# A change to a kernel

A Trainium2 kernel in raw Bass. Each change is traced through the code before it is run; then its result is given, and at the end why.

## The inputs

From the reference program:

~~~python
kernel_name = 'mk_adj_preln_d4_adj_r2_645b92'
~~~

The reference program's inputs, by name, type and shape:

~~~text
x: float32 [64, 128, 128]
adj: float32 [64, 128, 128]
L0_gnn_pool_p: float32 [128]
L0_gnn_W_ih: float32 [384, 128]
L0_gnn_W_hh: float32 [384, 128]
L0_gnn_b_ih: float32 [384]
L0_gnn_b_hh: float32 [384]
L0_gnn_W0: float32 [1, 128, 128]
L1_gnn_W_ioux: float32 [256, 128]
L1_gnn_b_ioux: float32 [256]
L1_gnn_W_iouh: float32 [256, 128]
L1_gnn_b_iouh: float32 [256]
L1_gnn_W_coux: float32 [128, 128]
L1_gnn_b_coux: float32 [128]
L1_gnn_W_couh: float32 [128, 128]
L1_gnn_b_couh: float32 [128]
L2_gnn_eps: float32 [1]
L2_gnn_W1: float32 [128, 256]
L2_gnn_b1: float32 [256]
L2_gnn_W2: float32 [256, 128]
L2_gnn_b2: float32 [128]
L3_gnn_W_rel: float32 [128, 128]
L3_gnn_b_rel: float32 [128]
L3_gnn_W_root: float32 [128, 128]
L3_gnn_ln_gamma: float32 [128]
L3_gnn_ln_beta: float32 [128]
~~~

## The kernel

This version passes the check below. Parts that the changes do not touch are left out, as marked.

~~~python
from contextlib import ExitStack
import concourse.bass as bass
from concourse import mybir
F32 = mybir.dt.float32
BF16 = mybir.dt.bfloat16
ALU = mybir.AluOpType
ACT = mybir.ActivationFunctionType
AX_X = mybir.AxisListType.X
P = 128
# ... lines 10 to 16 stand in the diff
        return
    eng.wait_ge(sem, count)
def pipeline(eng, total, steps):
    last = max(lag for lag, _ in steps)
    def one(s, su, q):
        for lag, step in steps:
            if q is None:
                t = s - lag
                if 0 <= t < total:
                    step(t, t // UN, t % UN)
            else:
                step(q * UN + (su - lag), q + (su - lag) // UN, (su - lag) % UN)
    for s in range(PRO):
        one(s, 0, None)
    with eng.Fori(PRO // UN, total // UN) as q:
        for su in range(UN):
# ... lines 33 to 38 stand in the diff
    return tile[:, bass.ds(t, 1), :].rearrange("p a d -> p (a d)")
def rows(tensor, t):
    if isinstance(t, int):
        return tensor[t, :, :]
    return tensor[bass.ds(t, 1), :, :].rearrange("a n m -> n (a m)")
def part(tile, t, c):
    if isinstance(t, int):
        return tile[:, t, c, :]
    return tile[:, bass.ds(t, 1), c, :].rearrange("p a d -> p (a d)")
def graph_layers(nc, d, out):
    x, adj = d["x"], d["adj"]
    T, N, D = x.shape
# ... lines 51 to 57 left out
    with ExitStack() as ctx:
        def sb(name, shape):
            return ctx.enter_context(nc.sbuf_tensor(name, shape, F32))
        def sem(name):
            return ctx.enter_context(nc.semaphore(name))
        banks = [ctx.enter_context(nc.psum_tensor(f"bank{i}", [P, 512], F32)) for i in range(8)]
        ident = sb("ident", [P, P])
# ... lines 65 to 72 stand in the diff
        w2 = sb("w2", [P, 2, P])
        wrr = sb("wrr", [P, 2, P])
        p_bc = sb("p_bc", [P, P])
# ... lines 76 to 78 left out
        bcol = sb("bcol", [P, 16])
        bias = sb("bias", [P, 8])
# ... lines 81 to 86 stand in the diff
        hb_f = sb("hb_f", [P, T, 3 * D // 2])
        adjb = adjb_f[:, :, :].bitcast(BF16).rearrange("p t (c n) -> p t c n", c=3)
        hb = hb_f[:, :, :].bitcast(BF16).rearrange("p t (c n) -> p t c n", c=3)
        x_res = hb_f[:, :, 0:D]
        h_t = sb("h_t", [P, N, T])
# ... lines 92 to 105 stand in the diff
        dsum = sb("dsum", [P, UN, 4])
        cnt = sb("cnt", [P, UN, 4])
# ... lines 108 to 110 left out
        z_s = sb("z_s", [P, P])
# ... lines 112 to 115 left out
        omz_s = sb("omz_s", [P, P])
        m_s = sb("m_s", [P, P])
# ... lines 118 to 125 stand in the diff
        s_xload = [sem("x_head_loaded"), sem("x_rest_loaded")]
        s_wt_ps = sem("w_turned")
# ... lines 128 to 130 left out
        s_rpn = sem("pool_norm_ready")
        s_alone = sem("lone_wait")
        adj_in = [sem(f"adj_in{i}") for i in range(UN)]
        at_out = [sem(f"at_out{i}") for i in range(UN)]
        s_anout = [sem(f"adjn_stored{i}") for i in range(UN)]
        x1_out = [sem(f"x1_stored{i}") for i in range(UN)]
# ... lines 137 to 145 stand in the diff
        xa_ps, xa_sb = sem("xa_product"), sem("xa_copied")
        r_ps, z_ps, n_ps = sem("r_gate_sum"), sem("z_gate_sum"), sem("n_gate_sum")
        r_done, z_done, n_done = sem("r_ready"), sem("z_ready"), sem("n_ready")
        hn_done, pre_done, zo_done, m_done, w_ready, omz_done = (sem("hn_scaled"), sem("n_input_ready"), sem("zw_ready"),
# ... lines 150 to 152 left out
        a1_done, ra_done, a2_done, split_done = (sem("adj_part1"), sem("adj_rest"), sem("adj_part2"),
# ... lines 154 to 160 stand in the diff
        def alone(eng):
            eng.sem_inc(s_alone, 1)
# ... lines 163 to 202 left out
        def slots(width=1):
            first = taken[0]
            taken[0] += UN * width
# ... lines 206 to 216 stand in the diff
        ac_ld = [sem(f"ac_ld{i}") for i in range(UN)]
        o_st = [sem(f"o_st{i}") for i in range(UN)]
        q_x2, q_ae = sem("x2_ready"), sem("adj_eps_ready")
        q_st = [sem(f"q_st{i}") for i in range(3)]
# ... lines 221 to 232 stand in the diff
        NW = 26
        block = ctx.enter_context(nc.Block())
        @block.sync
        def _(sp):
            sp.dma_start(x_res[:, 0:PRO, :], x[0:PRO, :, :].rearrange("t n d -> n t d")).then_inc(s_xload[0], 16)
            loads = [0]
            def w(dst, src):
                sp.dma_start(dst, src).then_inc(s_wload, 16)
# ... lines 241 to 260 left out
            assert loads[0] == NW - 2, loads
# ... lines 262 to 267 stand in the diff
            def store_at(t, q, u):
                need(sp, at_sb, t + 1)
                dst = rows(at_scr, t)
                sp.dma_start(dst, pa_s[:, u, 1, :]).then_inc(at_out[u], 16)
            def store_adjn(t, q, u):
                need(sp, adjn_done, t + 1)
                dst = rows(an_scr, t)
                sp.dma_start(dst, an_s[:, u, :]).then_inc(s_anout[u], 16)
# ... lines 276 to 282 stand in the diff
            for m in range(NBLK):
                sp.dma_start(coef[:, m, :, :], piece[:, m, :, :]).then_inc(s_coef, 16)
            for g in range(NG):
                for k in range(BLK):
                    src = bass.AP(an_scr.tensor, g * GB * N * N + k * N + BLK,
                                  [[N * N, GB], [BLK * N + BLK, NBLK - 1], [1, BLK]])
                    sp.dma_start(next_r[k * GB:(k + 1) * GB, :, g, :], src).then_inc(s_coef, 16)
            for m in range(NBLK):
                sp.wait_ge(s_hts, m + 1)
# ... lines 292 to 299 left out
            def load_ae(t, q, u):
# ... lines 301 to 303 left out
            def load_x(t, q, u):
# ... lines 305 to 307 left out
            def load_ac(t, q, u):
                need(sp, q_cvp, t - UN + 1)
                src = rows(at_scr, t)
                sp.dma_start(ac_in[:, u, :], src).then_inc(ac_ld[u], 16)
            def store_out(t, q, u):
                need(sp, q_o, t + 1)
                dst = rows(out, t)
                sp.dma_start(dst, o_s[:, u, :]).then_inc(o_st[u], 16)
            for u in range(UN):
                sp.wait_ge(at_out[u], 16 * (T // UN))
                sp.wait_ge(x1_out[u], 16 * (T // UN))
# ... lines 319 to 325 stand in the diff
        def _(pool):
            g = nc.gpsimd
            g.memset(mhalf[:, :], -0.5).then_inc(s_const, 1)
            g.memset(epsc[:, :], LN_EPS).then_inc(s_const, 1)
# ... lines 330 to 339 left out
            for k in range(BLK):
                pool.wait_ge(s_const, 8 + k)
# ... lines 342 to 354 stand in the diff
                    need(pool, done, t + 1)
                    if not isinstance(t, int):
                        alone(pool)
# ... lines 358 to 368 stand in the diff
                need(pool, s_xp, m + 1)
                if isinstance(m, int):
                    row = next_r[:, m, :, :]
                else:
                    row = next_r[:, bass.ds(m, 1), :, :].rearrange("p a g i -> p (a g) i")
                    alone(pool)
# ... lines 375 to 396 left out
            def adj_eps(t, q, u):
                need(pool, q_agp, t - UN + 1)
                need(pool, in_ld[u], 48 * (q + 1))
                g.tensor_tensor(ae_s[:, u, :], ae_in[:, u, :], eye_eps[:, :], ALU.add).then_inc(q_ae, 1)
            def x2b(t, q, u):
                need(pool, q_x2, t + 1)
                if not isinstance(t, int):
                    alone(pool)
                g.tensor_tensor(at(x_res, t), x2_s[:, u, :], b2_bc[:, :], ALU.add).then_inc(q_x2b, 1)
            def x3h(t, q, u):
                need(pool, q_h3, t + 1)
                if not isinstance(t, int):
                    alone(pool)
# ... lines 410 to 416 stand in the diff
            a.preload_act_table_set("sigmoid_and_others")
            for c in range(4):
                n = min(4, 13 - 4 * c)
                act.wait_ge(s_wt_ps, c + 1)
                a.activation(w_t[:, 4 * c:4 * c + n, :], banks[c][:, 0:n * P], ACT.Copy).then_inc(s_wt_sb, 1)
            a.activation(bcol[:, :], banks[3][:, P:P + 16], ACT.Copy).then_inc(s_wt_sb, 1)
            act.wait_ge(s_wt_sb, 5)
            a.activation(w_s[:, 0, :], w_t[:, W_0, :], ACT.Copy).then_inc(w_ready, 1)
            act.wait_ge(s_bias, 1)
            act.wait_ge(s_rpn, 1)
            def sig_r(t, q, u):
                need(act, r_ps, t + 1)
                need(act, hn_done, t)
                a.activation(r_s[:, :], bR[:, (u % 2) * P:(u % 2 + 1) * P], ACT.Sigmoid, bias=bias[:, 0:1]).then_inc(r_done, 1)
# ... lines 431 to 439 stand in the diff
                a.activation(n_s[:, :], pre_s[:, :], ACT.Tanh, bias=bcol[:, 2:3]).then_inc(n_done, 1)
            def copy_at(t, q, u):
                need(act, at_out[u], 16 * q)
# ... lines 443 to 452 stand in the diff
                a.activation(th[:, u, :], score[:, u, :], ACT.Tanh, scale=rpn[:, 0:1]).then_inc(th_done, 1)
            def copy_xa(t, q, u):
                need(act, out_ps, t - UN + 1)
                need(act, xa_ps, t + 1)
                a.activation(xa_s[:, u, :], bXA[:, 0:2 * P], ACT.Copy).then_inc(xa_sb, 1)
            def copy_wn(t, q, u):
                need(act, out_ps, t - 1)
# ... lines 460 to 473 stand in the diff
                    alone(act)
                a.activation(part(adjb, t, 0), an_s[:, u, :], ACT.Copy).then_inc(a1_done, 1)
            def split_a2(t, q, u):
                need(act, ra_done, t + 1)
                if not isinstance(t, int):
                    alone(act)
                a.activation(part(adjb, t, 1), ra_s[:, u, :], ACT.Copy).then_inc(a2_done, 1)
            def split_h2(t, q, u):
# ... lines 482 to 484 left out
                a.activation(part(hb, t, 1), rh_s[:, u, :], ACT.Copy).then_inc(h2_done, 1)
            def copy_ht(t, q, u):
                need(act, wt_ps, min(t + 4, T) if isinstance(t, int) else t + 4)
                need(act, ht_ps, t + 1)
                if isinstance(t, int):
                    dst = h_t[:, :, t:t + 1]
                else:
# ... lines 492 to 500 stand in the diff
                if isinstance(m, int):
# ... lines 502 to 504 left out
                a.activation(ab_s[:, piece * GB:(piece + 1) * GB, :, :].rearrange("p t c i -> p (t c) i"), src,
                             ACT.Copy).then_inc(s_ab, 1)
            act.wait_ge(split_done, T)
            for piece in range(NG):
                next_adj(0, piece)
            def nodes(m, is_last):
                for k in range(BLK):
                    n = m * BLK + k
                    col = slice(k * T, (k + 1) * T)
# ... lines 514 to 523 left out
                    if k == 0 and not (isinstance(m, int) and m == 0):
                        need(act, s_hr, m)
                        a.activation(hntb[:, :, 1, :], hrest[:, :, :], ACT.Copy).then_inc(s_h2, 1)
                need(act, s_hscr, 16 * NG * m)
                need(act, s_htp, m + 1)
                a.activation(hnt_s[:, :, :], bW[:, :], ACT.Copy).then_inc(s_hts, 1)
                if not is_last:
                    need(act, s_hrow, 16 * NG * m)
                    need(act, s_hts, m + 1)
                    a.activation(hntb[:, :, 0, :], hnt_s[:, :, :], ACT.Copy).then_inc(s_h1, 1)
            nodes(0, False)
            with act.Fori(1, NBLK - 1) as m:
                nodes(m, False)
# ... lines 537 to 544 stand in the diff
                a.activation(agg_s[:, u, :], (banks[0], banks[7])[u % 2][:, 0:P], ACT.Copy).then_inc(q_ags, 1)
            def hidden(t, q, u):
# ... lines 547 to 550 left out
                for c in range(2):
                    a.activation(hid_s[:, u // 2, c, :], banks[1][:, 2 * c * P:2 * (c + 1) * P], ACT.Relu,
                                 bias=bcol[:, 12 + c:13 + c]).then_inc(q_his, 1)
# ... lines 554 to 561 stand in the diff
                a.activation(g3_s[:, u, :], banks[3][:, 0:P], ACT.Identity, bias=bcol[:, 15:16],
                             scale=bcol[:, 14:15]).then_inc(q_g3, 1)
            def copy_y1(t, q, u):
# ... lines 565 to 571 stand in the diff
            dve.wait_ge(s_wload, 16 * (NW - 2))
            v.scalar_tensor_tensor(out=junk[:, 0, :], in0=p_bc[:, :], scalar=1.0, in1=p_bc[:, :], op0=ALU.mult,
                                   op1=ALU.mult, accum_out=pn2[:, :]).then_inc(s_setp, 1)
            dve.wait_ge(s_wt_sb, 5)
            v.tensor_tensor(bias[:, 0:2], bcol[:, 0:2], bcol[:, 3:5], ALU.add)
            v.tensor_tensor(bias[:, 2:4], bcol[:, 6:8], bcol[:, 8:10], ALU.add)
            v.tensor_tensor(bias[:, 4:5], bcol[:, 10:11], bcol[:, 11:12], ALU.add)
# ... lines 579 to 586 stand in the diff
                    v.bn_stats(st[:, u, :], src(t, u)).then_inc(st_sem, 1)
                return step
            def aggregate(st, mv, st_sem, mv_sem):
                def step(t, q, u):
                    need(dve, st_sem, t + 1)
                    if not isinstance(t, int):
                        alone(dve)
# ... lines 594 to 607 stand in the diff
                    dve.wait_ge(s_xload[0 if t < PRO else 1], 16)
# ... lines 609 to 626 stand in the diff
                need(dve, sb_ps, t + 1)
                v.tensor_scalar(junk[:, 1, :], bSB[:, 0:P], score[:, u, :], 0.0, ALU.is_gt, ALU.add,
                                accum_out=cnt[:, u, 0:1])
                v.scalar_tensor_tensor(out=junk[:, 2, :], in0=bSB[:, 0:P], scalar=score[:, u, :], in1=below[:, :],
                                       op0=ALU.is_equal, op1=ALU.mult, accum_out=cnt[:, u, 1:2]).then_inc(rk, 1)
            def scale_adj(t, q, u):
                need(dve, s_anout[u], 16 * q)
                need(dve, split_done, t - UN + 1)
                v.tensor_tensor(an_s[:, u, :], adj_s[:, u, :], bSB[:, P:2 * P], ALU.mult).then_inc(adjn_done, 1)
            def rank2(t, q, u):
                need(dve, rk, t * 2 + 1)
                v.tensor_tensor(cnt[:, u, 2:3], cnt[:, u, 0:1], cnt[:, u, 1:2], ALU.add).then_inc(rk, 1)
            def rank3(t, q, u):
# ... lines 640 to 642 left out
                v.tensor_scalar(pa_s[:, u, 0, :], iota[:, :], cnt[:, u, 2:3], th[:, u, :], ALU.is_equal,
                                ALU.mult).then_inc(pick_done, 1)
            def gate_n(t, q, u):
                need(dve, n_ps, t + 1)
                need(dve, r_done, t + 1)
                v.scalar_tensor_tensor(out=hn_s[:, :], in0=bN[:, 2 * P + (u % 2) * P:3 * P + (u % 2) * P],
                                       scalar=bcol[:, 5:6], in1=r_s[:, :],
                                       op0=ALU.add, op1=ALU.mult).then_inc(hn_done, 1)
            def gate_n2(t, q, u):
                need(dve, hn_done, t + 1)
                v.tensor_tensor(pre_s[:, :], hn_s[:, :], bN[:, (u % 2) * P:(u % 2 + 1) * P],
                                ALU.add).then_inc(pre_done, 1)
# ... lines 655 to 660 stand in the diff
                v.tensor_tensor(m_s[:, :], omz_s[:, :], n_s[:, :], ALU.mult).then_inc(m_done, 1)
            def new_w2(t, q, u):
                need(dve, zo_done, t + 1)
                need(dve, wt_ps, t - 1)
                need(dve, m_done, t + 1)
                v.tensor_tensor(w_s[:, (u + 1) % 2, :], m_s[:, :], zw_s[:, :], ALU.add).then_inc(w_ready, 1)
            def x1(t, q, u):
                need(dve, out_ps, t + 1)
                v.tensor_tensor(at(x_res, t), at(x_res, t), bO[:, 0:P], ALU.add).then_inc(x1_done, 1)
            def stats_b(t, q, u):
                need(dve, x1_done, t + 1)
# ... lines 672 to 687 stand in the diff
            def nodes(m, is_last):
                VS = 80
                done = [0]
                def count(ins):
                    done[0] += 1
# ... lines 693 to 700 left out
                for k in range(BLK):
# ... lines 702 to 723 left out
                    if k < BLK - 1:
                        rest = BLK - 1 - k
                        bank = (bSB, bXA)[k % 2]
# ... lines 727 to 755 left out
                while done[0] < VS:
                    dve.sem_inc(s_v, VS - done[0])
                    done[0] = VS
# ... lines 759 to 761 left out
            nodes(NBLK - 1, True)
            dve.wait_ge(s_xp, NBLK)
            def x2(t, q, u):
# ... lines 765 to 775 stand in the diff
                need(dve, q_w2p, t + 1)
                v.tensor_tensor(x3_s[:, u, :], at(x_res, t), (banks[2], banks[6])[u % 2][:, 0:P],
                                ALU.add).then_inc(q_x3, 1)
            def spread3(i, src, ready):
                def step(t, q, u):
                    need(dve, ready, t + 1)
                    v.bn_stats(st3[:, i, u, :], src[:, u, :]).then_inc(q_st[i], 1)
# ... lines 783 to 798 stand in the diff
            def finish_b(t, q, u):
                need(dve, o_st[u], 16 * q)
                need(dve, q_x3h, t + 1)
# ... lines 802 to 810 stand in the diff
            pe.wait_ge(s_wload, 16 * (NW - 2))
# ... lines 812 to 818 left out
            def add(out_, l, r, start=False):
                return mm(out_, l, r, start=start, stop=True, skip_group_check=True)
            def turn_adj(t, q, u):
                need(pe, at_sb, t)
                need(pe, adj_in[u], 16 * (q + 1))
                turn(bAT[:, 0:P], adj_s[:, u, :], ident[:, :]).then_inc(at_ps, 1)
# ... lines 825 to 831 stand in the diff
                need(pe, xa_sb, t)
                need(pe, hA, t + 1)
                need(pe, at_sb, t + 1)
                need(pe, pick_done, t + 1)
                mm(bXA[:, 0:2 * P], h_a[:, u, :], pa_s[:, u, :, :].rearrange("p c n -> p (c n)"),
                   start=True, stop=True).then_inc(xa_ps, 1)
            def gru_in(t, q, u):
                if u % 2 == 0:
# ... lines 840 to 846 stand in the diff
                need(pe, w_ready, t + 1)
                c = (u % 2) * P
                add(bR[:, c:c + P], w_t[:, W_HH, :], w_s[:, u % 2, :]).then_inc(r_ps, 1)
                add(bN[:, 2 * P + c:3 * P + c], w_t[:, W_HH + 2, :], w_s[:, u % 2, :]).then_inc(n_ps, 1)
                add(bZ[:, c:c + P], w_t[:, W_HH + 1, :], w_s[:, u % 2, :]).then_inc(z_ps, 1)
            def turn_w(t, q, u):
# ... lines 853 to 856 left out
            def layer0(t, q, u):
# ... lines 858 to 860 left out
            def turn_h(t, q, u):
                need(pe, ht_sb, t)
# ... lines 863 to 870 stand in the diff
                    for i, (c, e) in enumerate(TERMS):
                        if b % GB == 0 and i == 0:
                            need(pe, s_ab, m * NG + b // GB + 1)
                        ins = add(bAT[:, b * BLK:(b + 1) * BLK], hb[:, b, c, :], ab_s[:, b, e, :], b == 0 and i == 0)
# ... lines 875 to 883 left out
            def spread_row(m, k):
# ... lines 885 to 892 left out
                bank = (bSB, bXA)[k % 2]
# ... lines 894 to 907 left out
            def nodes(m, is_last):
                share = [0, 0, 10, 11, 11, 11, 11, 10]
                b0 = 0
                for k in range(BLK):
                    n = m * BLK + k
                    col = slice(k * T, (k + 1) * T)
# ... lines 914 to 962 left out
            def aggregate(t, q, u):
                need(pe, q_ags, t - 1)
                need(pe, q_h2, t + 1)
                need(pe, q_ae, t + 1)
                mm((banks[0], banks[7])[u % 2][:, 0:P], h2_s[:, u, :], ae_s[:, u, :], start=True,
                   stop=True).then_inc(q_agp, 1)
            def mlp_in(t, q, u):
# ... lines 970 to 973 left out
                two = agg_s[:, u - 1:u + 1, :].rearrange("p a n -> p (a n)")
                mm(banks[1][:, 0:2 * P], w1[:, 0, :], two, start=True, stop=True)
                mm(banks[1][:, 2 * P:4 * P], w1[:, 1, :], two, start=True, stop=True).then_inc(q_hip, 1)
            def mlp_out(t, q, u):
                need(pe, q_x3, t - 1)
                need(pe, q_his, 4 * q + 2 * (u // 2) + 2)
                bank = (banks[2], banks[6])[u % 2]
                col = slice((u % 2) * P, (u % 2 + 1) * P)
                mm(bank[:, 0:P], hid_s[:, u // 2, 0, col], w2[:, 0, :], start=True, stop=False)
                mm(bank[:, 0:P], hid_s[:, u // 2, 1, col], w2[:, 1, :], start=False, stop=True).then_inc(q_w2p, 1)
            def turn_n3(t, q, u):
                need(pe, q_g3, t)
                need(pe, q_n3, t + 1)
                turn(banks[3][:, 0:P], n3_s[:, u, :], ident[:, :]).then_inc(q_n3p, 1)
            def rel_root(t, q, u):
                need(pe, q_cb, t - 1)
                need(pe, q_g3, t + 1)
                add(banks[4 + u % 2][:, 0:2 * P], g3_s[:, u, :], wrr[:, :, :].rearrange("p c n -> p (c n)"),
                    True).then_inc(q_y1p, 1)
            def conv(t, q, u):
# ... lines 994 to 1000 stand in the diff
        'L3_gnn_W_rel', 'L3_gnn_b_rel', 'L3_gnn_W_root', 'L3_gnn_ln_gamma', 'L3_gnn_ln_beta']
# ... lines 1002 to 1016 left out
~~~

## The check

Each version is built for the chip and then run in the instruction-level simulator with its race detector on. The run must end, and the outputs must be finite and agree with the reference within bounds. A version can fail by a data race, a semaphore race, a deadlock, NaN or inf, wrong values, a read of memory that it has not written, or a refusal by the build. The simulator fills memory that was never written with NaN and refuses most reads of bytes that still belong to an earlier tile.

## Change 1, to the kernel above

~~~diff
--- before.py
+++ after.py
@@ -10,7 +10,7 @@
 UN = 4
 BLK = 8
 GB = P // BLK
-PRO = 16
+PRO = 20
 LN_EPS = 1e-5
 def need(eng, sem, count):
     if isinstance(count, int) and count <= 0:
@@ -33,6 +33,8 @@
             one(None, su, q)
     for s in range(total, total + last):
         one(s, 0, None)
+def pairs(q, u):
+    return q * 2 + u // 2 + 1
 def at(tile, t):
     if isinstance(t, int):
         return tile[:, t, :]
@@ -65,8 +67,8 @@
         below = sb("below", [P, P])
         iota = sb("iota", [P, P])
         diag16 = sb("diag16", [P, GB])
-        mhalf = sb("mhalf", [P, 1])
-        epsc = sb("epsc", [P, 1])
+        mhalf = sb("mhalf", [P, 2])
+        epsc = sb("epsc", [P, 2])
         w_nat = sb("w_nat", [P, 13, P])
         w_t = sb("w_t", [P, 13, P])
         w1 = sb("w1", [P, 2, P])
@@ -81,6 +83,7 @@
         eps1 = sb("eps1", [P, 1])
         eye_eps = sb("eye_eps", [P, P])
         junk = sb("junk", [P, 3, P])
+        junk_a = sb("junk_a", [P, P])
         pn2 = sb("pn2", [P, 1])
         rpn = sb("rpn", [P, 1])
         adjb_f = sb("adjb_f", [P, T, 3 * N // 2])
@@ -92,14 +95,13 @@
         coef = sb("coef", [T, NBLK, BLK, BLK])
         next_r = sb("next_r", [P, NBLK - 1, NG, BLK])
         adj_s = sb("adj_s", [P, UN, N])
-        pa_s = sb("pa_s", [P, UN, 2, P])
+        slots1 = sb("slots1", [P, UN, 4, P])
+        pa_s = slots1[:, :, 0:2, :]
         an_s = sb("an_s", [P, UN, N])
-        ra_s = sb("ra_s", [P, UN, N])
-        rh_s = sb("rh_s", [P, UN, D])
+        ra_s, rh_s = slots1[:, :, 2, :], slots1[:, :, 3, :]
         st_a = sb("st_a", [P, UN, 6])
         mv_a = sb("mv_a", [P, UN, 2])
-        rs_a = sb("rs_a", [P, UN, 2])
-        xn_a = sb("xn_a", [P, UN, D])
+        rs_a = sb("rs_a", [P, UN, 3])
         h_a = sb("h_a", [P, UN, D])
         score = sb("score", [P, UN, 1])
         th = sb("th", [P, UN, 1])
@@ -118,8 +120,7 @@
         wn_s = sb("wn_s", [P, 2, P])
         st_b = sb("st_b", [P, UN, 6])
         mv_b = sb("mv_b", [P, UN, 2])
-        rs_b = sb("rs_b", [P, UN, 2])
-        xn_b = sb("xn_b", [P, 2, D])
+        rs_b = sb("rs_b", [P, UN, 3])
         h_b = sb("h_b", [P, UN, D])
         s_const = sem("const_ready")
         s_wload = sem("weights_loaded")
@@ -137,9 +138,9 @@
         s_coef = sem("coef_loaded")
         at_ps, at_sb = sem("at_turned"), sem("at_copied")
         stA, mvA, rsA0, rsA = sem("stats_a"), sem("mean_var_a"), sem("var_eps_a"), sem("rstd_a")
-        xnA, hA = sem("normed_a"), sem("h_a_ready")
+        nmA, hA = sem("mean_rstd_a"), sem("h_a_ready")
         sc_done, th_done = sem("score_ready"), sem("tanh_score_ready")
-        dv = sem("row_sum_steps")
+        sum_done, dv = sem("row_sum_ready"), sem("row_sum_steps")
         sb_ps = sem("score_dinv_spread")
         rk, pick_done = sem("rank_steps"), sem("pick_ready")
         adjn_done = sem("adjn_ready")
@@ -154,7 +155,7 @@
                                                  sem("adj_part3"))
         h1_done, rh_done, h2_done = sem("h_part1"), sem("h_rest"), sem("h_part2")
         stB, mvB, rsB0, rsB = sem("stats_b"), sem("mean_var_b"), sem("var_eps_b"), sem("rstd_b")
-        xnB, hB, hnat = sem("normed_b"), sem("h_b_ready"), sem("h_part3")
+        nmB, hB, hnat = sem("mean_rstd_b"), sem("h_b_ready"), sem("h_part3")
         ht_ps, ht_sb = sem("h_b_turned"), sem("h_t_ready")
         bR, bZ, bN, bAT, bSB, bXA, bW, bO = banks
         W_IH, W_HH, W_0, W_IX, W_IH1, W_CX, W_CH = 0, 3, 6, 7, 9, 11, 12
@@ -206,11 +207,11 @@
             return slot_space[:, first * P:taken[0] * P].rearrange("p (u n) -> p u n", u=UN)
         st3 = sb("st3", [P, 3, UN, 6])
         mv3 = sb("mv3", [P, 3, UN, 2])
-        rs3 = sb("rs3", [P, 3, UN, 2])
+        rs3 = sb("rs3", [P, 3, UN, 3])
         ae_in, ac_in, ae_s = slots(), slots(), slots()
-        x2_s, xn2, h2_s, agg_s, hid_s = slots(), slots(), slots(), slots(), slots(2)
+        x2_s, h2_s, agg_s, hid_s = slots(), slots(), slots(), slots(2)
         hid_s = hid_s.rearrange("p (a c) n -> p a c n", c=2)
-        x3_s, xn3, h3_s, n3_s, g3_s = slots(), slots(), slots(), slots(), slots()
+        x3_s, h3_s, n3_s, g3_s = slots(), slots(), slots(), slots()
         h_in = slots()
         y1_s, cb_s, o_s = slots(), slots(), h_t[:, 0:2 * UN, :].rearrange("p (u c) n -> p u (c n)", u=UN)
         in_ld = [sem(f"graph_in{i}") for i in range(UN)]
@@ -221,12 +222,13 @@
         q_mv = [sem(f"q_mv{i}") for i in range(3)]
         q_ve = [sem(f"q_ve{i}") for i in range(3)]
         q_rs = [sem(f"q_rs{i}") for i in range(3)]
-        q_xn2, q_h2 = sem("xn2_ready"), sem("h2_ready")
+        q_nm = [sem(f"q_nm{i}") for i in range(3)]
+        q_h2 = sem("h2_ready")
         q_x2b = sem("x2b_ready")
         q_agp, q_ags = sem("agg_product"), sem("agg_copied")
         q_hip, q_his = sem("hidden_product"), sem("hidden_ready")
         q_w2p, q_x3 = sem("w2_product"), sem("x3_ready")
-        q_xn3, q_h3, q_x3h, q_n3 = sem("xn3_ready"), sem("h3_ready"), sem("x3h_ready"), sem("n3_ready")
+        q_h3, q_x3h, q_n3 = sem("h3_ready"), sem("x3h_ready"), sem("n3_ready")
         q_n3p, q_g3 = sem("n3_turned"), sem("g3_ready")
         q_y1p, q_y1, q_cvp = sem("y1_product"), sem("y1_copied"), sem("conv_product")
         q_cb, q_o = sem("conv_biased"), sem("out_ready")
@@ -262,6 +264,7 @@
             sp.dma_start(x_res[:, PRO:T, :], x[PRO:T, :, :].rearrange("t n d -> n t d")).then_inc(s_xload[1], 16)
             def load_adj(t, q, u):
                 need(sp, at_ps, t - UN + 1)
+                need(sp, sum_done, t - UN + 1)
                 need(sp, adjn_done, t - UN + 1)
                 src = rows(adj, t)
                 sp.dma_start(adj_s[:, u, :], src).then_inc(adj_in[u], 16)
@@ -276,7 +279,7 @@
             def store_x1(t, q, u):
                 need(sp, x1_done, t + 1)
                 sp.dma_start(rows(x1_scr, t), at(x_res, t)).then_inc(x1_out[u], 16)
-            pipeline(sp, T, [(0, load_adj), (3, store_at), (4, store_adjn), (9, store_x1)])
+            pipeline(sp, T, [(0, load_adj), (3, store_at), (5, store_adjn), (10, store_x1)])
             for u in range(UN):
                 sp.wait_ge(s_anout[u], 16 * (T // UN))
             piece = bass.AP(an_scr.tensor, 0, [[N * N, T], [BLK * N + BLK, NBLK], [N, BLK], [1, BLK]])
@@ -319,7 +322,7 @@
             sp.wait_ge(s_hscr, 16 * NG * NBLK)
             sp.wait_ge(s_hrow, 16 * NG * (NBLK - 1))
             sp.wait_ge(s_xp, NBLK)
-            pipeline(sp, T, [(0, load_x), (0, load_ae), (9, load_ac), (13, store_out)])
+            pipeline(sp, T, [(0, load_x), (0, load_ae), (11, load_ac), (16, store_out)])
             for u in range(UN):
                 sp.wait_ge(o_st[u], 16 * (T // UN))
         @block.gpsimd
@@ -342,13 +345,18 @@
                 g.affine_select(out=diag16[:, :], in_=diag16[:, :], compare_op=ALU.not_equal, fill=1.0,
                                 base=-GB * k, pattern=[[-1, GB]], channel_multiplier=1).then_inc(s_const, 1)
             pool.wait_ge(s_setp, 1)
-            g.tensor_tensor(rpn[:, :], pn2[:, :], mhalf[:, :], ALU.pow).then_inc(s_rpn, 1)
+            g.tensor_tensor(rpn[:, :], pn2[:, :], mhalf[:, 0:1], ALU.pow).then_inc(s_rpn, 1)
             def rstd(mv, ve_sem, mv_sem, out_sem, rs):
                 def step(t, q, u):
+                    if u % 2 == 0:
+                        return
+                    two = slice(u - 1, u + 1)
                     need(pool, mv_sem, t + 1)
-                    g.tensor_tensor(rs[:, u, 0:1], mv[:, u, 1:2], epsc[:, :], ALU.add).then_inc(ve_sem, 1)
-                    need(pool, ve_sem, t + 1)
-                    g.tensor_tensor(rs[:, u, 1:2], rs[:, u, 0:1], mhalf[:, :], ALU.pow).then_inc(out_sem, 1)
+                    g.tensor_tensor(rs[:, two, 0:1], mv[:, two, 1:2], epsc[:, 0:2].rearrange("p (a b) -> p a b", b=1),
+                                    ALU.add).then_inc(ve_sem, 1)
+                    need(pool, ve_sem, pairs(q, u))
+                    g.tensor_tensor(rs[:, two, 1:2], rs[:, two, 0:1], mhalf[:, 0:2].rearrange("p (a b) -> p a b", b=1),
+                                    ALU.pow).then_inc(out_sem, 1)
                 return step
             def rest(done, whole, left, parts, i, out_sem):
                 def step(t, q, u):
@@ -358,11 +366,11 @@
                     dst = left[:, u, :] if i == 0 else part(parts, t, 2)
                     g.tensor_tensor(dst, whole[:, u, :], part(parts, t, i), ALU.subtract).then_inc(out_sem, 1)
                 return step
-            pipeline(pool, T, [(8, rstd(mv_b, rsB0, mvB, rsB, rs_b)), (5, rest(a2_done, ra_s, None, adjb, 1, split_done)),
-                               (4, rest(a1_done, an_s, ra_s, adjb, 0, ra_done)),
-                               (10, rest(h2_done, rh_s, None, hb, 1, hnat)),
-                               (9, rest(h1_done, h_b, rh_s, hb, 0, rh_done)),
-                               (1, rstd(mv_a, rsA0, mvA, rsA, rs_a))])
+            pipeline(pool, T, [(6, rest(a1_done, an_s, ra_s, adjb, 0, ra_done)),
+                               (8, rest(a2_done, ra_s, None, adjb, 1, split_done)),
+                               (1, rstd(mv_a, rsA0, mvA, rsA, rs_a)), (9, rstd(mv_b, rsB0, mvB, rsB, rs_b)),
+                               (12, rest(h1_done, h_b, rh_s, hb, 0, rh_done)),
+                               (13, rest(h2_done, rh_s, None, hb, 1, hnat))])
             pool.wait_ge(s_coef, 16 * (NBLK + NG * BLK))
             g.tensor_copy(cf_s[:, :, :], coef[:, 0, :, :]).then_inc(s_cfs, 1)
             def block_work(m):
@@ -410,7 +418,7 @@
                 g.tensor_tensor(at(x_res, t), x3_s[:, u, :], h3_s[:, u, :], ALU.add).then_inc(q_x3h, 1)
             def r3(i):
                 return rstd(mv3[:, i, :, :], q_ve[i], q_mv[i], q_rs[i], rs3[:, i, :, :])
-            pipeline(pool, T, [(1, adj_eps), (1, r3(0)), (6, r3(1)), (1, x2b), (8, r3(2)), (7, x3h)])
+            pipeline(pool, T, [(1, adj_eps), (9, x3h), (1, r3(0)), (7, r3(1)), (10, r3(2)), (1, x2b)])
         @block.scalar
         def _(act):
             a = nc.scalar
@@ -431,9 +439,8 @@
             def sig_z(t, q, u):
                 need(act, z_ps, t + 1)
                 need(act, w_ready, t + 1)
-                col = bZ[:, (u % 2) * P:(u % 2 + 1) * P]
-                a.activation(z_s[:, :], col, ACT.Sigmoid, bias=bias[:, 1:2]).then_inc(z_done, 1)
-                a.activation(omz_s[:, :], col, ACT.Sigmoid, bias=bias[:, 5:6], scale=-1.0).then_inc(omz_done, 1)
+                a.activation(z_s[:, :], bZ[:, (u % 2) * P:(u % 2 + 1) * P], ACT.Sigmoid,
+                             bias=bias[:, 1:2]).then_inc(z_done, 1)
             def tanh_n(t, q, u):
                 need(act, pre_done, t + 1)
                 need(act, m_done, t)
@@ -443,10 +450,16 @@
                 need(act, xa_ps, t - UN + 1)
                 need(act, at_ps, t + 1)
                 a.activation(pa_s[:, u, 1, :], bAT[:, 0:P], ACT.Copy).then_inc(at_sb, 1)
+            def row_sum(t, q, u):
+                need(act, dv, (t - UN + 1) * 3)
+                need(act, sum_done, t)
+                need(act, adj_in[u], 16 * (q + 1))
+                a.activation(junk_a[:, :], adj_s[:, u, :], ACT.Copy, accum_out=dsum[:, u, 0:1]).then_inc(sum_done, 1)
             def relu_a(t, q, u):
                 need(act, xa_ps, t - UN + 1)
-                need(act, xnA, t + 1)
-                a.activation(h_a[:, u, :], xn_a[:, u, :], ACT.Relu).then_inc(hA, 1)
+                need(act, nmA, q * 2 + u // 2 + 1)
+                a.activation(h_a[:, u, :], at(x_res, t), ACT.Relu, bias=rs_a[:, u, 2:3],
+                             scale=rs_a[:, u, 1:2]).then_inc(hA, 1)
             def tanh_score(t, q, u):
                 need(act, pick_done, t - UN + 1)
                 need(act, sc_done, t + 1)
@@ -460,14 +473,17 @@
                 need(act, wt_ps, t + 1)
                 a.activation(wn_s[:, u % 2, :], bW[:, 0:P], ACT.Copy).then_inc(wn_sb, 1)
             def relu_b(t, q, u):
-                need(act, hnat, t - UN + 1)
+                need(act, rh_done, t - UN + 1)
                 need(act, ht_ps, t - UN + 1)
-                need(act, xnB, t + 1)
-                a.activation(h_b[:, u, :], xn_b[:, u % 2, :], ACT.Relu).then_inc(hB, 1)
+                need(act, nmB, q * 2 + u // 2 + 1)
+                a.activation(h_b[:, u, :], at(x_res, t), ACT.Relu, bias=rs_b[:, u, 2:3],
+                             scale=rs_b[:, u, 1:2]).then_inc(hB, 1)
+            def split_h1(t, q, u):
                 need(act, x1_out[u], 16 * (q + 1))
+                need(act, hB, t + 1)
                 if not isinstance(t, int):
                     alone(act)
-                a.activation(part(hb, t, 0), xn_b[:, u % 2, :], ACT.Relu).then_inc(h1_done, 1)
+                a.activation(part(hb, t, 0), h_b[:, u, :], ACT.Copy).then_inc(h1_done, 1)
             def split_a1(t, q, u):
                 need(act, adjn_done, t + 1)
                 if not isinstance(t, int):
@@ -492,9 +508,9 @@
                     alone(act)
                     dst = h_t[:, :, bass.ds(t, 1)]
                 a.activation(dst, bW[:, P:2 * P].rearrange("p (n a) -> p n a", a=1), ACT.Copy).then_inc(ht_sb, 1)
-            pipeline(act, T, [(6, sig_r), (1, copy_at), (4, copy_xa), (6, sig_z), (2, relu_a), (3, tanh_score),
-                              (6, tanh_n), (7, copy_wn), (4, split_a1), (5, split_a2), (9, relu_b),
-                              (10, copy_ht), (10, split_h2)])
+            pipeline(act, T, [(7, sig_r), (4, tanh_score), (7, sig_z), (2, row_sum), (7, tanh_n), (2, copy_at),
+                              (5, copy_xa), (3, relu_a), (11, relu_b), (8, copy_wn), (5, split_a1), (7, split_a2),
+                              (12, split_h1), (11, copy_ht), (13, split_h2)])
             adjb_rows = adjb.rearrange("p t c n -> p (t c) n")
             def next_adj(m, piece):
                 first = slice(piece * GB * 3, (piece + 1) * GB * 3)
@@ -537,8 +553,9 @@
             nodes(NBLK - 1, True)
             def relu2(t, q, u):
                 need(act, q_agp, t - UN + 1)
-                need(act, q_xn2, t + 1)
-                a.activation(h2_s[:, u, :], xn2[:, u, :], ACT.Relu).then_inc(q_h2, 1)
+                need(act, q_nm[0], q * 2 + u // 2 + 1)
+                a.activation(h2_s[:, u, :], x2_s[:, u, :], ACT.Relu, bias=rs3[:, 0, u, 2:3],
+                             scale=rs3[:, 0, u, 1:2]).then_inc(q_h2, 1)
             def copy_agg(t, q, u):
                 need(act, q_hip, (t - UN + 1) // 2 if isinstance(t, int) else 2 * q + (u // 2) - 1)
                 need(act, q_agp, t + 1)
@@ -554,8 +571,14 @@
             def relu3(t, q, u):
                 need(act, q_x3h, t - UN + 1)
                 need(act, q_n3, t - UN + 1)
-                need(act, q_xn3, t + 1)
-                a.activation(h3_s[:, u, :], xn3[:, u, :], ACT.Relu).then_inc(q_h3, 1)
+                need(act, q_nm[1], q * 2 + u // 2 + 1)
+                a.activation(h3_s[:, u, :], x3_s[:, u, :], ACT.Relu, bias=rs3[:, 1, u, 2:3],
+                             scale=rs3[:, 1, u, 1:2]).then_inc(q_h3, 1)
+            def norm_h3(t, q, u):
+                need(act, q_n3p, t - UN + 1)
+                need(act, q_nm[2], q * 2 + u // 2 + 1)
+                a.activation(n3_s[:, u, :], h3_s[:, u, :], ACT.Identity, bias=rs3[:, 2, u, 2:3],
+                             scale=rs3[:, 2, u, 1:2]).then_inc(q_n3, 1)
             def turn_g(t, q, u):
                 need(act, q_cvp, t - UN + 1)
                 need(act, q_n3p, t + 1)
@@ -565,7 +588,8 @@
                 need(act, q_cvp, t - UN + 1)
                 need(act, q_y1p, t + 1)
                 a.activation(y1_s[:, u, :], banks[4 + u % 2][:, 0:P], ACT.Copy).then_inc(q_y1, 1)
-            pipeline(act, T, [(3, copy_agg), (11, copy_y1), (10, turn_g), (2, relu2), (7, relu3), (4, hidden)])
+            pipeline(act, T, [(4, copy_agg), (14, copy_y1), (13, turn_g), (3, relu2), (9, relu3), (12, norm_h3),
+                              (5, hidden)])
         @block.vector
         def _(dve):
             v = nc.vector
@@ -579,8 +603,6 @@
             v.tensor_scalar(eps1[:, :], eps1[:, :], 1.0, None, ALU.add).then_inc(s_setp, 1)
             dve.wait_ge(s_const, 8)
             dve.wait_ge(s_setp, 2)
-            v.tensor_scalar(bias[:, 5:6], bias[:, 1:2], -1.0, None, ALU.mult)
-            v.tensor_scalar(bias[:, 6:7], bias[:, 3:4], -1.0, None, ALU.mult)
             v.tensor_scalar(eye_eps[:, :], ident[:, :], eps1[:, 0:1], None, ALU.mult).then_inc(s_bias, 1)
             def spread_of(src, st, st_sem):
                 def step(t, q, u):
@@ -594,14 +616,19 @@
                     v.bn_aggr(mv[:, u, :], st[:, u, :]).then_inc(mv_sem, 1)
                 return step
             xload = [False]
-            def norm_a(t, q, u):
-                need(dve, hA, t - UN + 1)
-                need(dve, rsA, t + 1)
-                v.tensor_scalar(xn_a[:, u, :], at(x_res, t), mv_a[:, u, 0:1], rs_a[:, u, 1:2], ALU.subtract,
-                                ALU.mult).then_inc(xnA, 1)
+            def mean_rstd(mv, rs, rs_sem, h_sem, out_sem):
+                def step(t, q, u):
+                    if u % 2 == 0:
+                        return
+                    two = slice(u - 1, u + 1)
+                    need(dve, h_sem, t - UN + 1)
+                    need(dve, rs_sem, pairs(q, u))
+                    v.scalar_tensor_tensor(out=rs[:, two, 2:3], in0=mv[:, two, 0:1], scalar=-1.0, in1=rs[:, two, 1:2],
+                                           op0=ALU.mult, op1=ALU.mult).then_inc(out_sem, 1)
+                return step
             def score_a(t, q, u):
-                need(dve, xnA, t + 1)
-                v.scalar_tensor_tensor(out=junk[:, 0, :], in0=xn_a[:, u, :], scalar=0.0, in1=p_bc[:, :], op0=ALU.max,
+                need(dve, hA, t + 1)
+                v.scalar_tensor_tensor(out=junk[:, 0, :], in0=h_a[:, u, :], scalar=1.0, in1=p_bc[:, :], op0=ALU.mult,
                                        op1=ALU.mult, accum_out=score[:, u, :]).then_inc(sc_done, 1)
             def stats_a(t, q, u):
                 if isinstance(t, int):
@@ -609,18 +636,15 @@
                 elif not xload[0]:
                     dve.wait_ge(s_xload[1], 16)
                 spread_of(lambda t, u: at(x_res, t), st_a, stA)(t, q, u)
-            def sum1(t, q, u):
-                need(dve, adj_in[u], 16 * (q + 1))
-                v.tensor_reduce(dsum[:, u, 0:1], adj_s[:, u, :], AX_X, ALU.add).then_inc(dv, 1)
             def sum2(t, q, u):
-                need(dve, dv, t * 4 + 1)
+                need(dve, sum_done, t + 1)
                 v.tensor_scalar(dsum[:, u, 1:2], dsum[:, u, 0:1], 0.0, dsum[:, u, 0:1], ALU.is_equal,
                                 ALU.add).then_inc(dv, 1)
             def sum3(t, q, u):
-                need(dve, dv, t * 4 + 2)
+                need(dve, dv, t * 3 + 1)
                 v.reciprocal(dsum[:, u, 2:3], dsum[:, u, 1:2]).then_inc(dv, 1)
             def sum4(t, q, u):
-                need(dve, dv, t * 4 + 3)
+                need(dve, dv, t * 3 + 2)
                 v.tensor_scalar(dsum[:, u, 3:4], dsum[:, u, 0:1], 0.0, dsum[:, u, 2:3], ALU.not_equal,
                                 ALU.mult).then_inc(dv, 1)
             def rank1(t, q, u):
@@ -655,6 +679,10 @@
             def gate_z(t, q, u):
                 need(dve, z_done, t + 1)
                 v.tensor_tensor(zw_s[:, :], z_s[:, :], w_s[:, u % 2, :], ALU.mult).then_inc(zo_done, 1)
+            def one_minus_z(t, q, u):
+                need(dve, m_done, t)
+                need(dve, z_done, t + 1)
+                v.tensor_scalar(omz_s[:, :], z_s[:, :], -1.0, 1.0, ALU.mult, ALU.add).then_inc(omz_done, 1)
             def new_w(t, q, u):
                 need(dve, omz_done, t + 1)
                 need(dve, n_done, t + 1)
@@ -672,16 +700,11 @@
                 if not isinstance(t, int):
                     alone(dve)
                 spread_of(lambda t, u: at(x_res, t), st_b, stB)(t, q, u)
-            def norm_b(t, q, u):
-                need(dve, h1_done, t - 1)
-                need(dve, rsB, t + 1)
-                v.tensor_scalar(xn_b[:, u % 2, :], at(x_res, t), mv_b[:, u, 0:1], rs_b[:, u, 1:2], ALU.subtract,
-                                ALU.mult).then_inc(xnB, 1)
-            pipeline(dve, T, [(2, norm_a), (2, sum1), (6, gate_n), (2, score_a), (6, gate_n2), (3, rank1),
-                              (2, sum2), (3, scale_adj), (3, rank2), (2, sum3), (6, gate_z), (3, rank3),
-                              (2, sum4), (8, x1), (1, stats_a), (6, new_w), (8, stats_b), (6, new_w2),
-                              (1, aggregate(st_a, mv_a, stA, mvA)), (9, norm_b),
-                              (8, aggregate(st_b, mv_b, stB, mvB))])
+            pipeline(dve, T, [(7, gate_n), (3, sum2), (7, gate_n2), (4, rank1), (7, one_minus_z), (3, sum3),
+                              (2, mean_rstd(mv_a, rs_a, rsA, hA, nmA)), (10, mean_rstd(mv_b, rs_b, rsB, hB, nmB)),
+                              (7, gate_z), (3, sum4), (7, new_w), (4, rank2), (4, scale_adj), (7, new_w2), (3, score_a),
+                              (4, rank3), (9, x1), (1, stats_a), (9, stats_b), (1, aggregate(st_a, mv_a, stA, mvA)),
+                              (9, aggregate(st_b, mv_b, stB, mvB))])
             steps = [0]
             def grouped(ap):
                 return ap.rearrange("p (g b) -> p g b", g=NG)
@@ -765,11 +788,6 @@
                 need(dve, q_x2b, t - UN + 1)
                 need(dve, in_ld[u], 48 * (q + 1))
                 v.tensor_tensor(x2_s[:, u, :], at(x_res, t), h_in[:, u, :], ALU.add).then_inc(q_x2, 1)
-            def norm2(t, q, u):
-                need(dve, q_h2, t - UN + 1)
-                need(dve, q_rs[0], t + 1)
-                v.tensor_scalar(xn2[:, u, :], x2_s[:, u, :], mv3[:, 0, u, 0:1], rs3[:, 0, u, 1:2], ALU.subtract,
-                                ALU.mult).then_inc(q_xn2, 1)
             def x3(t, q, u):
                 need(dve, q_x3h, t - UN + 1)
                 need(dve, q_x2b, t + 1)
@@ -783,16 +801,6 @@
                 return step
             def aggregate3(i):
                 return aggregate(st3[:, i, :, :], mv3[:, i, :, :], q_st[i], q_mv[i])
-            def norm3(t, q, u):
-                need(dve, q_h3, t - UN + 1)
-                need(dve, q_rs[1], t + 1)
-                v.tensor_scalar(xn3[:, u, :], x3_s[:, u, :], mv3[:, 1, u, 0:1], rs3[:, 1, u, 1:2], ALU.subtract,
-                                ALU.mult).then_inc(q_xn3, 1)
-            def norm_h3(t, q, u):
-                need(dve, q_n3p, t - UN + 1)
-                need(dve, q_rs[2], t + 1)
-                v.tensor_scalar(n3_s[:, u, :], h3_s[:, u, :], mv3[:, 2, u, 0:1], rs3[:, 2, u, 1:2], ALU.subtract,
-                                ALU.mult).then_inc(q_n3, 1)
             def finish_a(t, q, u):
                 need(dve, q_cvp, t + 1)
                 v.tensor_tensor(cb_s[:, u, :], banks[4 + u % 2][:, P:2 * P], brel_bc[:, :], ALU.add).then_inc(q_cb, 1)
@@ -802,9 +810,11 @@
                 need(dve, q_cb, t + 1)
                 v.scalar_tensor_tensor(out=o_s[:, u, :], in0=cb_s[:, u, :], scalar=0.0, in1=at(x_res, t),
                                        op0=ALU.max, op1=ALU.add).then_inc(q_o, 1)
-            pipeline(dve, T, [(6, x3), (1, x2), (2, norm2), (7, norm3), (9, norm_h3), (12, finish_a),
-                              (6, spread3(1, x3_s, q_x3)), (1, spread3(0, x2_s, q_x2)), (8, spread3(2, h3_s, q_h3)),
-                              (6, aggregate3(1)), (1, aggregate3(0)), (8, aggregate3(2)), (12, finish_b)])
+            def nm3(i, h_sem):
+                return mean_rstd(mv3[:, i, :, :], rs3[:, i, :, :], q_rs[i], h_sem, q_nm[i])
+            pipeline(dve, T, [(7, x3), (1, x2), (2, nm3(0, q_h2)), (8, nm3(1, q_h3)), (11, nm3(2, q_n3)), (15, finish_a),
+                              (7, spread3(1, x3_s, q_x3)), (1, spread3(0, x2_s, q_x2)), (10, spread3(2, h3_s, q_h3)),
+                              (7, aggregate3(1)), (1, aggregate3(0)), (10, aggregate3(2)), (15, finish_b)])
         @block.tensor
         def _(pe):
             mm, turn = nc.tensor.matmul, nc.tensor.transpose
@@ -825,7 +835,7 @@
             def spread(t, q, u):
                 need(pe, adjn_done, t)
                 need(pe, sc_done, t + 1)
-                need(pe, dv, t * 4 + 4)
+                need(pe, dv, t * 3 + 3)
                 turn(bSB[:, 0:P], score[:, u, :].to_broadcast([P, P]), ident[:, :])
                 turn(bSB[:, P:2 * P], dsum[:, u, 3:4].to_broadcast([P, P]), ident[:, :]).then_inc(sb_ps, 1)
             def pick_rows(t, q, u):
@@ -840,7 +850,7 @@
                     return
                 two = xa_s[:, u - 1:u + 1, 0:P]
                 need(pe, xa_sb, t + 1)
-                for bank, done, w in ((bR, r_done, W_IH), (bZ, omz_done, W_IH + 1), (bN, pre_done, W_IH + 2)):
+                for bank, done, w in ((bR, r_done, W_IH), (bZ, z_done, W_IH + 1), (bN, pre_done, W_IH + 2)):
                     need(pe, done, t - 1)
                     add(bank[:, 0:2 * P].rearrange("p (c n) -> p c n", c=2), w_t[:, w, :], two, True)
             def gru_state(t, q, u):
@@ -863,8 +873,8 @@
                 need(pe, wn_sb, min(t + 3, T) if isinstance(t, int) else t + 3)
                 need(pe, hB, t + 1)
                 turn(bW[:, P:2 * P], h_b[:, u, :], ident[:, :]).then_inc(ht_ps, 1)
-            pipeline(pe, T, [(6, gru_state), (4, pick_rows), (3, spread), (8, layer0), (1, turn_adj), (10, turn_h),
-                             (7, turn_w), (4, gru_in)])
+            pipeline(pe, T, [(7, gru_state), (9, layer0), (5, pick_rows), (4, spread), (2, turn_adj), (11, turn_h),
+                             (8, turn_w), (5, gru_in)])
             TERMS = ((0, 0), (0, 1), (1, 0), (0, 2), (1, 1), (2, 0))
             def gather(m, graphs):
                 for b in graphs:
@@ -994,7 +1004,7 @@
                 need(pe, q_y1, t + 1)
                 need(pe, ac_ld[u], 16 * (q + 1))
                 add(banks[4 + u % 2][:, P:2 * P], ac_in[:, u, :], y1_s[:, u, :]).then_inc(q_cvp, 1)
-            pipeline(pe, T, [(6, mlp_out), (3, aggregate), (12, conv), (10, turn_n3), (4, mlp_in), (11, rel_root)])
+            pipeline(pe, T, [(7, mlp_out), (4, aggregate), (15, conv), (13, turn_n3), (5, mlp_in), (14, rel_root)])
 _INS = ['x', 'adj', 'L0_gnn_pool_p', 'L0_gnn_W_ih', 'L0_gnn_W_hh', 'L0_gnn_b_ih', 'L0_gnn_b_hh', 'L0_gnn_W0',
         'L1_gnn_W_ioux', 'L1_gnn_b_ioux', 'L1_gnn_W_iouh', 'L1_gnn_b_iouh', 'L1_gnn_W_coux', 'L1_gnn_b_coux',
         'L1_gnn_W_couh', 'L1_gnn_b_couh', 'L2_gnn_eps', 'L2_gnn_W1', 'L2_gnn_b1', 'L2_gnn_W2', 'L2_gnn_b2',
~~~

### Trace

1. Hunks in order.
- `PRO` goes from 16 to 20, and `pairs` is new. `mhalf` and `epsc` get two columns.
- `junk_a` is new. `pa_s`, `ra_s` and `rh_s` become views of `slots1`. The `rs_*` tiles get a third column. `xn_a`, `xn_b`, `xn2` and `xn3` go away.
- Semaphores: `nmA`, `nmB`, `q_nm` and `sum_done` are new, and the `xn` ones are removed.
- SP: `load_adj` also waits on `sum_done`, and the lags shift. Pool: `rstd` runs once per pair.
- ACT: `row_sum` and `split_h1` are new. The relus and `norm_h3` read the raw rows with scale and bias.
- DVE: the `norm` steps are replaced by `mean_rstd`, `sum1` goes, and `one_minus_z` is added. `dv` counts 3 per graph.
- PE: the lags shift, `spread` waits on `dv` at `t * 3 + 3`, and `gru_in` waits on `z_done`.

2. `PRO = 20`. The largest lag is 16 (`store_out`). The loop starts at q = 5, so the smallest t is 4 and no negative t appears there. 20 is a multiple of `UN`. `s_xload` splits at `PRO` in both the load and `stats_a`, so they agree.

3. Pair counts. For u=1, `pairs` is 2q+1, and for u=3 it is 2q+2. `rstd` and `mean_rstd` each increment once per pair. relu_a(0) wants `nmA` >= 1, given by mean_rstd(1) at s=3, which is the trip in which relu_a(0) is issued. In that trip DVE reaches `mean_rstd` without needing relu_a(0), so no cycle forms. Operands are [P,2,1] on all sides, in SBUF. The value -mean·rstd as bias with scale rstd is the same normalisation.

4. `row_sum`. It writes `dsum` column 0 after `dv` >= 3(t-3), which means sum4(t-4) is done. `load_adj` waits `sum_done` before it overwrites `adj_s`. sum2 waits `sum_done`, sum3 waits 3t+1, sum4 waits 3t+2 and `spread` waits 3t+3. The chain is consistent.

5. z gate. `one_minus_z` reads `z_s` after `z_done`. sig_z(t+1) overwrites `z_s` only after `w_ready` for t+1, and new_w2(t) waits `m_done` (which needed `omz_done`) and `zo_done`. `bZ` is read only by sig_z now, so `z_done` suffices for `gru_in`. Closed.

6. `rs_a` reuse. Pool rewrites the rstd column for pair (t-1, t) after `mvA` >= t+1. A reader is now ACT, relu_a(t-4). Before aggregate(t), at s=t+1, DVE ran score_a(t-2), which waits `hA` >= t-1. That orders relu_a(t-4) first.

7. `rs_b` reuse. DVE's own `mean_rstd` wait reaches only `hB` >= t-5 by then, which is too little alone. However x1(t) waits `out_ps` >= t+1, and PE issues layer0(t) at s=t+9, after turn_h(t-3) at s=t+8, which waits `hB` >= t-2. Covered, the first trips included: for t=5, turn_h(2) waits `hB` >= 3.

8. `split_h1` writes over the first 256 bytes of the x row. It waits `x1_out` and `hB` >= t+1. DVE's stats of that row precede `nmB`. `h_b` reuse waits `rh_done` and `ht_ps`, and `split_h1` itself precedes `rh_done`. Closed.

9. Last phase, `x3_s`: relu3 on ACT now reads it. x3(t) waits `q_x3h` >= t-3. Pool's x3h(t-4) waits `q_h3` >= t-3, so relu3(t-4) is done. This wait also covers `rs3` index 1. For index 2, aggregate3(2)(t) follows `q_h3` >= t+1, and relu3(t) waits `q_n3` >= t-3, so norm_h3(t-4) is done.

10. `x2_s`: who reads it now? `a.activation(h2_s[:, u, :], x2_s[:, u, :], ACT.Relu, bias=rs3[:, 0, u, 2:3], ...` on ACT. Before, norm2 on DVE read it. The writer x2(t) waits `need(dve, q_x2b, t - UN + 1)` and `in_ld[u]`. x2b(t-4) on Pool waits only `q_x2`, so it says nothing of relu2(t-4). Does something else order them?

11. Middle trip, t=24, s=25: DVE issues x3(18) before x2(24), and it waits `q_w2p` >= 19. PE issues mlp_out(18) at s=25, after aggregate(20) at s=24, whose wait is `need(pe, q_h2, t + 1)`, that is 21. So relu2(20) is done. The steady loop is covered by accident of the lags.

12. First reuse, t=4, s=5: x3 would be t=-2 and is not issued. DVE has issued x2(0..3), their stats and aggregates, and nm3(0) for t=1 at s=3, whose `q_h2` wait has a count <= 0. It has waited on `q_rs[0]` >= 1, `q_x2b` >= 1 and `in_ld[0]` >= 96. relu2(0) needs only `q_nm[0]` >= 1, which nm3(0) gives at s=3. After that increment DVE goes on through x2(3) to x2(4) and writes slot 0 with no wait on `q_h2` or on anything after relu2(0). x2(5) against relu2(1) is the same, since x3(-1) is absent.

13. Could `in_ld` supply the order? The waits inside `load_ae` and `load_x` are left out. The visible consumers of their buffers are adj_eps(0) (`q_ae`) and x2(0) (`q_x2`), neither of which follows relu2(0). A wait on `q_agp` or `q_h2` in those lines would help, and that is not shown.

14. The same hole exists for `rs3` index 0. Pool's pow for pair (4,5) rewrites slots 0 and 1 of column 1 after `q_mv[0]` >= 6, given by aggregate3(0)(5) at s=6. DVE's only `q_h2` waits so far, from nm3 at t=1 and t=3, had counts -2 and 0 and were skipped. x3 at s=6 is t=-1. relu2(0) and relu2(1) read that column as `scale` with no edge to the pow. The third column is safe, since nm3(0) at t=5 waits `q_h2` >= 2.

15. Remaining places. `ra_s` reuse: rest(t) waits `a1_done` >= t+1, and split_a1(t) at s=t+5 follows split_a2(t-4) at s=t+3 in ACT's queue. `copy_xa` wants `out_ps` >= t-3, from layer0(t-4) in the same trip, which needs copy_wn(t-4) of the trip before. No cycle there. Space: `slots1` equals the tiles it replaces and the `xn` tiles free room, so growth is not a concern.

16. Ranking. Deadlock, counts and values close in the steps above. What stays open is the missing order between relu2(0) on ACT and x2(4) on DVE over `x2_s`, then between relu2(0)/(1) and Pool's pow on `rs3`. Both occur in the prologue trips of the last phase, and a detector that follows semaphore order should report one. The remaining doubt is the unseen waits of the two load steps. The forecast is a data race.

Verdict before the run: it fails with a data race (chance of passing: 19 in 100).

### Result

The version failed with a semaphore race.

~~~text
SemaphoreRace: SP (I-414) increments semaphore 124:x1_stored2 from 240 to 256 and is not ordered after Activation (I-3271)'s wait for it >= 240, which can be met by SP (I-406) (incremented it to 240) and also by this update: on hardware the wait may pass after either.
~~~

## Trying a fix

`x1_stored2` reaches 240 with `store_x1(58)` and 256 with `store_x1(62)`. ACT's wait for 240 is in `split_h1(58)`, s=70. The later store waits only on `x1_done` >= 63, and DVE issues `x1(62)` at s=71. Until s=70, `gate_n` pulls in `sig_r` of that same trip, behind the previous trip's split; at s=71 it would be `gate_n(64)`, which does not exist. The change removed `norm_b` and its `need(dve, h1_done, t - 1)`, the old order. `store_x1(t)` must follow `split_h1(t-4)`; a wait on `h1_done` there also covers slot 3. Removing `norm2` likewise left `x2(4)` free to overwrite `x2_s` under `relu2(0)`, and Pool's `pow` free over `rs3`, as steps 12 and 14 found. A `q_h2` wait in `x2` orders both.

~~~diff
--- before.py
+++ after.py
@@ -278,4 +278,5 @@
                 sp.dma_start(dst, an_s[:, u, :]).then_inc(s_anout[u], 16)
             def store_x1(t, q, u):
+                need(sp, h1_done, t - UN + 1)
                 need(sp, x1_done, t + 1)
                 sp.dma_start(rows(x1_scr, t), at(x_res, t)).then_inc(x1_out[u], 16)
@@ -786,4 +787,5 @@
             dve.wait_ge(s_xp, NBLK)
             def x2(t, q, u):
+                need(dve, q_h2, t - UN + 1)
                 need(dve, q_x2b, t - UN + 1)
                 need(dve, in_ld[u], 48 * (q + 1))
~~~

`split_h1(t-4)` is issued two trips before `store_x1(t)`, and `relu2(t-4)` two before `x2(t)`, so neither wait closes a cycle. `x2(5)` now follows `relu2(1)`, so `q_mv[0]` >= 6 carries that order to Pool's `pow`. No count or space changes. The left-out waits and the last phase, perhaps not reached by the failed run, remain the risk; a pass is likelier than not. Chance of passing: 77 in 100.

The patched version passed the check.

The run confirms that the patched version passes; it was not run on a chip. The `h1_done` wait cures the semaphore race and binds only for t=62 and 63. The `q_h2` wait stops `x2` from running ahead of `relu2`; no run tested it alone. "Pool's `pow` free over `rs3`" is false: `adj_eps(5)`, earlier in that trip, waits `q_agp` >= 2, and `aggregate(1)` waits `q_h2` >= 2.

## Why change 1 failed

Of equal increments such as these, one that a wait did not count is safe only when ordered after the wait or after the increments that the wait counted. The message reports a breach of that rule; the Trainium skill's DMA page gives the harm: two DMAs in flight on one semaphore can fill a count together. In the passing kernel `norm_b(60)`, issued before `x1(62)`, proved that the t=58 wait had passed. A chip could overwrite the x row of t=58 while it is still being stored.

The trace in hindsight. Step 8 closed `split_h1` with "It waits `x1_out` and `hB` >= t+1". It assumed that 16 * (q + 1) can be reached only by the store of the same t, and never asked what holds back the store four graphs later. Step 1 listed the `norm` steps as replaced without listing their waits, so `need(dve, h1_done, t - 1)` was never followed. Step 16's claim that the counts close is therefore false.

The fault of steps 10 to 13 was shown by no run: the message names only the semaphore. From the printed waits it is likely, though the waits of `load_ae` and `load_x` are left out. In the patched version `need(dve, q_h2, t - UN + 1)` in `x2` orders `relu2(0)` before `x2(4)`, and `relu2(1)` before `x2(5)`. Step 14, which step 16 repeats, is false: `relu2(0)` and `relu2(1)` precede the pow of pair (4,5) through `q_agp` even without the repair.

To carry over. When a change deletes a step, list its waits and find what else keeps the next DMA on each reused semaphore behind the wait for the previous one, or behind the previous DMA's completion. Test this in the drain trips too, where steps with smaller lags have stopped.
